# A change to a kernel

A Trainium2 kernel in raw Bass. Each change is traced through the code before it is run; then its result is given, and at the end why.

## The inputs

The reference program's inputs, by name, type and shape:

~~~text
x: float32 [8, 128, 512]
ctx_4096: float32 [8, 128, 512]
L0_attn_Wqk_w: float32 [128, 512]
L0_attn_Wqk_b: float32 [128]
L0_attn_Wv_w: float32 [64, 512]
L0_attn_Wv_b: float32 [64]
L0_attn_Wo_w: float32 [512, 64]
L0_attn_Wo_b: float32 [512]
L0_ffn_W: float32 [512, 512]
L0_ffn_b: float32 [512]
L0_ffn_A: float32 [64, 512]
L0_ffn_B: float32 [512, 64]
L0_ffn_gate_w: float32 [4, 512]
L0_ffn_gate_b: float32 [4]
L1_attn_codes_attn: int32 [4, 512, 512]
L1_attn_scales_attn: float32 [4, 512, 8]
L1_attn_codes_gu: int32 [2, 1792, 512]
L1_attn_scales_gu: float32 [2, 1792, 8]
L1_attn_codes_down: int32 [512, 1792]
L1_attn_scales_down: float32 [512, 28]
L1_attn_lora_A_h: float32 [6, 16, 512]
L1_attn_lora_A_down: float32 [16, 1792]
L1_attn_lora_B_attn: float32 [4, 512, 16]
L1_attn_lora_B_gu: float32 [2, 1792, 16]
L1_attn_lora_B_down: float32 [512, 16]
L1_xattn_Wq: float32 [512, 512]
L1_xattn_bq: float32 [512]
L1_xattn_Wk: float32 [512, 512]
L1_xattn_bk: float32 [512]
L1_ffn_gate_t: int32 [1792, 512]
L1_ffn_up_t: int32 [1792, 512]
L1_ffn_down_t: int32 [512, 1792]
L1_ffn_gate_s: float32 [1792]
L1_ffn_up_s: float32 [1792]
L1_ffn_down_s: float32 [512]
~~~

## The kernel

This version passes the check below. Parts that the changes do not touch are left out, as marked.

~~~python
from contextlib import ExitStack
import numpy as np
import concourse.bass as bass
from concourse import mybir
F32 = mybir.dt.float32
F32R = mybir.dt.float32r
I32 = mybir.dt.int32
ALU = mybir.AluOpType
ACT = mybir.ActivationFunctionType
AX = mybir.AxisListType
P = 128
NT = 8
T = NT * P
D = 512
KD = D // P
FF = 1792
NF = FF // P
# ... lines 18 to 22 left out
NP, PC = 4, T // 4
# ... lines 24 to 28 left out
RG = 2 * R1
O_ROW = 64
# ... lines 31 to 33 left out
NB = D // BLOCK
CH = 1024
RING = 2
TG = T // 512
# ... lines 38 to 79 left out
assert PLAN_END[1] < 2 * C_DN and PLAN_END[2] <= 2 * C_DN + NF - 6 and PLAN_END[-1] == U_GU
# ... lines 81 to 91 left out
def decoder_kernel(nc, i, out):
    kq_dram = nc.dram_tensor("kq", (P, KD, T), F32, kind="Internal").ap()
    heads_dram = nc.dram_tensor("heads_rows", (P, T), F32, kind="Internal").ap()
    beta_dram = nc.dram_tensor("beta", (1, T), F32, kind="Internal").ap()
    ctx = ExitStack()
    with ctx:
        def sb(name, shape, dt=F32):
            return ctx.enter_context(nc.sbuf_tensor(name, shape, dt))
        def sem(name):
            return ctx.enter_context(nc.semaphore(name))
        x = sb("x", [P, NT, D])
        with nc.sbuf_tensor("heads", [P, KD, T], F32) as heads_m:
            pass
        xh = sb("xh", [P, KD, T], F32R)
        with nc.sbuf_tensor("project", [P, KD, T], F32) as project_m:
            pass
        xl = sb("xl", [P, KD, T], F32R)
        line = sb("line", [P, 6, CH])
        codes = sb("codes", [P, RING, CH], I32)
        scales = sb("scales", [P, RING, CH])
        with nc.sbuf_tensor("more_lines", [P, 2, CH], F32) as more_lines:
            pass
        wh = sb("wh", [P, 2, CH], F32R)
        with nc.sbuf_tensor("early_w", [P, 2 * CH], F32) as early_w:
            pass
        wl = sb("wl", [P, 2, CH], F32R)
# ... lines 118 to 121 left out
        with nc.sbuf_tensor("folded", [3 * RG, T], F32) as folded_m:
            pass
        th = sb("th", [3 * RG, T], F32R)
        ff_s = sb("ff_s", [P, 2, 2])
        arena = sb("arena", [P, NF * T])
        fold = sb("fold", [P, NF, D])
        rbuf = sb("rbuf", [P, 2, D])
        ident = sb("ident", [P, P])
        st = sb("st", [P, 2, 6])
        mv = sb("mv", [P, 2, 2])
        rstd = sb("rstd", [P, 2, 3])
        minus_half = sb("minus_half", [P, 1])
        small = sb("small", [P, 2, 32])
        gate_v = sb("gate_v", [P, 2, 16])
        lmT = sb("lmT", [P, 2, P])
        probT = lmT
        prob = sb("prob", [P, 2, P])
        qk_b = sb("qk_b", [P, 1])
        v_b = sb("v_b", [HA, 1])
        g_b = sb("g_b", [P, NR])
        q_b = sb("q_b", [P, KD])
        k_b = sb("k_b", [P, KD])
        wb = sb("wb", [P, 2 * KD + 1])
        ones = sb("ones", [1, P])
        ds = line[:, 5, 0:D]
        hT = arena[:, :].rearrange("p (f t) -> p f t", f=NF)
        def carve(memory, start, n):
            return memory[:, start:start + n], start + n
        at = 0
        wsum, at = carve(arena, at, KD * D)
        woT, at = carve(arena, at, KD * D)
        shared, at = carve(arena, at, KD * D)
        xT_at = at
        xT, at = carve(arena, at, KD * T)
        wo0, at = carve(arena, at, D)
        agT, at = carve(arena, at, KD * (RMAX + NR))
        bT0, at = carve(arena, at, D)
        wk3, at = carve(arena, at, D)
        bT_d, at = carve(arena, at, D)
        a_d, at = carve(arena, at, DT * P)
        assert at <= NF * T
        w_at = 0
        wst, w_at = carve(early_w, w_at, CH)
        qkvT, w_at = carve(early_w, w_at, KD * 3 * HA)
        s_qkv, w_at = carve(early_w, w_at, 3 * KD * NB)
        lm, w_at = carve(early_w, w_at, 2 * RMAX)
        assert w_at <= 2 * CH
        qkvT, lm = qkvT.rearrange("p (j c) -> p j c", j=KD), lm.rearrange("p (s c) -> p s c", s=2)
        wsum, woT, shared, xT, agT = (m.rearrange("p (j c) -> p j c", j=KD) for m in (wsum, woT, shared, xT, agT))
        w0T = mT = wq1 = shared
        wk1 = [m[:, 0:D] for m in (bT0, bT_d, a_d, wk3)]
        lora_l = wo0[0:O_ROW + R1, :]
        KQ_F, BETA_F, CTX_F = KD, KD + 1, NF
        kqT, at = carve(arena, 0, KD * T)
        beta, at = carve(arena, at, T)
        assert at <= xT_at
        ctx1, at = carve(arena, xT_at + KD * T, NT * D)
        assert at <= NF * T
        kqT = kqT.rearrange("p (j t) -> p j t", j=KD)
        ctx1 = ctx1.rearrange("p (b c) -> p b c", b=NT)
        fold_flat = fold[:, :, :].rearrange("p f c -> p (f c)")
        t_dn = fold_flat.bitcast(I32).rearrange("p (f c) -> p f c", f=NF)
        at = 0
        attT, at = carve(fold_flat, at, 2 * P)
        mz, at = carve(fold_flat, at, HG * P)
        q_aug, at = carve(fold_flat, at, 2 * HG * P)
        pT, at = carve(fold_flat, at, 2 * HEADS * P)
        inverse, at = carve(fold_flat, at, P)
        ones8, at = carve(fold_flat, at, HG * ROWG)
        aT_gu, at = carve(fold_flat, at, KD * 3 * RG)
        attT, mz, ones8 = attT.rearrange("p (s t) -> p s t", s=2), mz.rearrange("p (g t) -> p g t", g=HG), ones8.rearrange("p (g c) -> p g c", g=HG)
        q_aug, pT = q_aug.rearrange("p (s g t) -> p s g t", s=2, g=HG), pT.rearrange("p (s i g t) -> p s i g t", s=2, i=HI, g=HG)
        mz_max = mz.rearrange("p g (i r) -> p i g r", r=ROWG)[:, :, :, 0]
        qT, kT = heads_m[:, 0:HG, :], heads_m[:, HG:2 * HG, :]
        heads_rows = heads_dram.rearrange("(w g i e) t -> i e (w g) t", w=2, g=HG, i=HI)
        project_f = project_m[:, :, :].rearrange("p k t -> p (k t)")
        p_at = 0
        qk_st, p_at = carve(project_f, p_at, T)
        vT, p_at = carve(project_f, p_at, T)
        vx, p_at = carve(project_f, p_at, NT * HEADS * ROWG)
        vx = vx.rearrange("p (b g i c) -> p b g i c", b=NT, g=HG, i=HI)
        ctxT = project_f.rearrange("p (g j t) -> p g j t", g=TG, j=KD)
        h_at = 0
# ... lines 205 to 216 stand in the diff
        bank += [heads_ps[:, n, :] for n in range(4)]
        bank += [ctx.enter_context(nc.psum_tensor(f"bank{n}", [P, 512], F32)) for n in (6, 7)]
        head_scores = heads_ps[:, :, 0:HG * P].rearrange("p i (g t) -> p i g t", g=HG)
        max_T = heads_ps[:, HI - 1, HG * P:2 * HG * P].rearrange("p (g t) -> p g t", g=HG)
        QK_BANK, VT_BANK, V_BANK = (0, 1, 0, 0), (7, 6, 7, 7), 6
        def gate_bank(s, tg):
            return bank[4 * s + tg][:, :]
        def up_bank(s, tg):
            return bank[4 * s + TG + tg][:, :]
        def x_small(b, n):
            return small[:, b % 2, 4 * (b // 2 % 2) + n:4 * (b // 2 % 2) + n + 1]
        in_x = [sem(f"in_x{n}") for n in range(4)]
        in_qk, in_pb, in_sqkv, in_bias, in_xn, in_xl, in_wo0 = sem("in_qk"), sem("in_pb"), sem("in_sqkv"), sem("in_bias"), sem("in_xn"), sem("in_xl"), sem("in_wo0")
# ... lines 230 to 236 stand in the diff
        in_gu = [sem(f"in_gu{n}") for n in range(2)]
        in_ctx1, in_kq, in_wk, in_wq, in_ds = sem("in_context1"), sem("in_kq"), sem("in_wk"), sem("in_wq"), sem("in_ds")
        in_tgu = [sem(f"in_tgu{n}") for n in range(2)]
        in_ts = [sem(f"in_ts{n}") for n in range(2)]
        in_tdn = sem("in_tdn")
        q_blank, k_blank, v_blank = sem("q_blank"), sem("k_blank"), sem("v_blank")
        ident_ready = sem("ident_ready")
        dve_step = sem("dve_step")
        pool_step = sem("pool_step")
        lines_drawn, joined, scaled = sem("lines_drawn"), sem("joined"), sem("scaled")
        hi_ready, w_ready = sem("hi_ready"), sem("w_ready")
        b_hi, b_ready = sem("b_hi"), sem("b_ready")
        a_hi, a_ready, t_ps, t_hi, t_ready = sem("a_hi"), sem("a_ready"), sem("t_ps"), sem("t_hi"), sem("t_ready")
        fold_ready, fold_kept = sem("fold_ready"), sem("fold_kept")
        ln_stats, ln_rstd, ln_sum, ln_done = sem("ln_stats"), sem("ln_rstd"), sem("ln_sum"), sem("ln_done")
        xt_ps, xt_ready, xl_ready, x2_ps, x2_ready = (sem(n) for n in ("xt_ps", "xt_ready", "xl_ready", "x2_ps", "x2_ready"))
        qk_ps, v_ps, qk_ready, vT_ready, vt_ps, v_ready = (sem(n) for n in ("qk_ps", "v_ps", "qk_ready", "vT_ready", "vt_ps", "v_ready"))
        s_ps, max_ready, max_ps, aug_ready, sT_ps, p_ready = (sem(n) for n in ("s_ps", "max_ready", "max_ps", "aug_ready", "sT_ps", "p_ready"))
        pv_ps, att_ready, o_ps = sem("pv_ps"), sem("att_ready"), sem("o_ps")
        sim_ps, sim_max, sim_exp, sim_p, cx_ps = (sem(n) for n in ("sim_ps", "sim_max", "sim_exp", "sim_p", "cx_ps"))
        ag_ps, lm_ready, lm_ps, lmT_ready, f0_ps = (sem(n) for n in ("ag_ps", "lm_ready", "lm_ps", "lmT_ready", "f0_ps"))
        af_ps, af_added, m_ps, m_ready, x1_ps, x1_ready, x1_sum = (sem(n) for n in ("af_ps", "af_added", "m_ps", "m_ready", "x1_ps", "x1_ready", "x1_sum"))
        gate_ps, up_ps, sil_ready, h_ready = (sem(n) for n in ("gate_ps", "up_ps", "sil_ready", "h_ready"))
        dn_hi, dn_ready, hu_used, d_ps = sem("dn_hi"), sem("dn_ready"), sem("hu_used"), sem("d_ps")
        kw_ps, kw_ready, kc_ps, kq_ps, kq_ready, kb_ps, kb_ready, kb_out = (sem(n) for n in ("kw_ps", "kw_ready", "kc_ps", "kq_ps", "kq_ready", "kb_ps", "kb_ready", "kb_out"))
        x_ps, x_max, x_exp, xpT_ps, xpT_ready, xo_ps = (sem(n) for n in ("x_ps", "x_max", "x_exp", "xpT_ps", "xpT_ready", "xo_ps"))
        t_cast, t_gate_ps, t_up_ps, t_sil, t_h = (sem(n) for n in ("t_cast", "t_gate_ps", "t_up_ps", "t_sil", "t_h"))
        t_dhi, t_dw, t_dlo, t_used, t_d_ps = (sem(n) for n in ("t_dhi", "t_dw", "t_dlo", "t_used", "t_d_ps"))
        out_done = sem("out_done")
        sp_seen = sem("sp_seen")
        block = ctx.enter_context(nc.Block())
        def chunk_dmas(c):
            return 1 if c < C_O else 3
        def codes_landed(eng, c):
            eng.wait_ge(in_codes[c % RING], 16 * sum(chunk_dmas(n) for n in range(c % RING, c + 1, RING)))
        def gu_slot(s):
            return (C_GU + s) % RING
        def early_line(n):
            return line[:, n, :] if n < 6 else more_lines[:, n - 6, :]
        def lower(s):
            return line[:, LOWER[s], :]
        def upper(s):
            return line[:, UPPER[s], :]
        def staged(n):
            return line[:, STAGED[n % 2], :]
        @block.sync
        def _(sp):
            sp.dma_start(qkvT, i["qkvT"]).then_inc(in_qk, 16)
            def project_in(n):
                sp.dma_start(xT[:, :, n * PC:(n + 1) * PC], i["xT"][:, :, n * PC:(n + 1) * PC]).then_inc(in_x[n], 16)
            def first_codes(c):
                sp.dma_start(codes[:, c, :], i["c_qkv"][c]).then_inc(in_codes[c], 16)
            def rows_to_heads(n):
                t = slice(n * PC, (n + 1) * PC)
                sp.wait_ge(qk_ready, n + 1)
                sp.dma_start(heads_dram[:, t], qk_st[:, t]).then_inc(rows_out[n], 16)
                sp.wait_ge(rows_out[n], 16)
                for k in range(HI):
                    sp.dma_start(heads_m[k * ROWG + 1:k * ROWG + HK, :, t], heads_rows[k][:, :, t]).then_inc(in_heads[n], 16)
            project_in(0)
            sp.dma_start(qk_b[:, :], i["qk_b"]).then_inc(in_pb, 16)
            sp.dma_start(v_b[:, :], i["v_b"]).then_inc(in_pb, 16)
            first_codes(0)
            project_in(1)
            sp.dma_start(s_qkv[:, :], i["s_qkv"]).then_inc(in_sqkv, 16)
            sp.wait_ge(q_blank, 1)
            sp.wait_ge(k_blank, 1)
            rows_to_heads(0)
            project_in(2)
            rows_to_heads(1)
            project_in(3)
            first_codes(1)
            rows_to_heads(2)
            sp.dma_start(wo0[:, :], i["wo0"]).then_inc(in_wo0, 16)
            sp.dma_start(x[:, 0:NT // 2, :], i["x"][:, 0:NT // 2, :]).then_inc(in_xn, 16)
            for d in range(KD):
                sp.dma_start(wk1[d], i["wk1"][d]).then_inc(in_wk, 16)
            sp.dma_start(wq1, i["wq1"]).then_inc(in_wq, 16)
            rows_to_heads(3)
            sp.dma_start(x[:, NT // 2:NT, :], i["x"][:, NT // 2:NT, :]).then_inc(in_xl, 16)
            sp.dma_start(g_b[:, :], i["g_b"].partition_broadcast(P)).then_inc(in_bias, 16)
# ... lines 318 to 325 stand in the diff
                                (scaled, 1)):
                    sp.wait_ge(done, n * (c - RING + 1))
                    if not isinstance(c, int):
                        sp.sem_inc(sp_seen, 1)
            def scales_of(dst, src):
                for half in range(2):
                    yield dst[half * BLOCK:(half + 1) * BLOCK], src(half)
            def load_chunk(c):
                slot_free(c)
                done = in_codes[c % RING]
                if c < C_O:
                    sp.dma_start(codes[:, c % RING, :], i["c_qkv"][c]).then_inc(done, 16)
                else:
                    what, n = ("o", c - C_O) if c < C_DN else ("dn", c - C_DN)
                    sp.dma_start(codes[:, c % RING, :], i["c_" + what][n]).then_inc(done, 16)
                    for dst, s_src in scales_of(scales[:, c % RING, :], lambda half: i["s_" + what][n, half:half + 1, :]):
                        sp.dma_start(dst, s_src.partition_broadcast(BLOCK)).then_inc(done, 16)
            def context_T(g):
                sp.dma_start(ctxT[:, g, :, :], i["ctxT"][:, :, g * 512:(g + 1) * 512]).then_inc(in_ctxT[g], 16)
            load_chunk(RING)
            sp.wait_ge(rows_out[NP - 1], 16)
            sp.wait_ge(vt_ps, 2)
            context_T(0)
            for c in range(RING + 1, PLAN_END[0] // 2 + RING):
                load_chunk(c)
            def keys_out(n):
# ... lines 352 to 362 stand in the diff
            sp.dma_start(a_d[0:DQ_ROWS, :], i["a_d"]).then_inc(in_lora, 16)
# ... lines 364 to 375 stand in the diff
            for n in range(2):
                sp.wait_ge(kq_out[n], 16 * NT // 2)
            sp.dma_start(lora_r, i["lora_r"]).then_inc(in_lora, 16)
            for c in range(after_keys + NT // 2, C_GU):
                load_chunk(c)
            with sp.Fori(0, NF // 2) as n:
                for s in range(2):
                    j = 2 * n + s
                    slot = gu_slot(s)
                    slot_free(C_GU + j)
                    sp.wait_ge(b_ready, j + 1)
                    sp.sem_inc(sp_seen, 1)
                    sp.dma_start(codes[:, slot, :],
                                 i["c_gu"][bass.ds(j, 1), :, :].rearrange("o p c -> (o p) c")).then_inc(in_gu[s], 16)
                    for half in range(2):
                        sp.dma_start(scales[half * BLOCK:(half + 1) * BLOCK, slot, :],
                                     i["s_gu"][bass.ds(j, 1), half, :].partition_broadcast(BLOCK).rearrange("p o c -> p (o c)")).then_inc(in_gu[s], 16)
                    sp.dma_start(b_gu[:, s, :], i["b_gu"][bass.ds(j, 1), :, :].rearrange("o r c -> (o r) c")).then_inc(in_gu[s], 16)
            sp.wait_ge(kb_out, 16)
            for used, dst, src, done in ((KQ_F, kqT, kq_dram, in_kq), (BETA_F, beta[0:1, :], beta_dram, in_kq), (CTX_F, ctx1, i["ctx"], in_ctx1)):
                sp.wait_ge(dn_ready, NF + used)
                sp.dma_start(dst, src).then_inc(done, 16)
            sp.wait_ge(d_ps, NT)
            sp.dma_start(t_dn, i["t_dn"]).then_inc(in_tdn, 16)
            sp.wait_ge(joined, DQ * C_END)
            sp.dma_start(ds, i["ds"].partition_broadcast(P)).then_inc(in_ds, 16)
            sp.wait_ge(lines_drawn, len(DRAWN) * C_END)
            with sp.Fori(0, NF // 2) as n:
                for s in range(2):
                    j = 2 * n + s
                    sp.wait_ge(t_cast, j + 1)
                    sp.sem_inc(sp_seen, 1)
                    sp.dma_start(codes[:, s, :],
                                 i["t_gu"][bass.ds(j, 1), :, :].rearrange("o p c -> (o p) c")).then_inc(in_tgu[s], 16)
                    sp.wait_ge(t_h, 2 * j + 2)
                    sp.sem_inc(sp_seen, 1)
                    sp.dma_start(ff_s[:, s, :], i["ts_gu"][bass.ds(j, 1), :, :].rearrange("o p c -> (o p) c")).then_inc(in_ts[s], 16)
            for b in range(NT):
                sp.wait_ge(ln_done, 5 * NT + b + 1)
                sp.dma_start(out[b, :, :], x[:, b, :]).then_inc(out_done, 16)
            sp.wait_ge(out_done, 16 * NT)
        @block.tensor
        def _(pe):
            def transpose_tile(b, src, dst, done=xt_ps):
                for k in range(KD):
                    last = pe.transpose(dst[:, k * P:(k + 1) * P], src[:, k * P:(k + 1) * P], ident[:, :])
                last.then_inc(done, 1)
            def projection(n):
                if n == 0:
                    pe.wait_ge(in_qk, 16)
                pe.wait_ge(in_x[n], 16)
                if n >= 2:
                    pe.wait_ge(qk_ready, (0, 0, 1, 3)[n])
                    pe.wait_ge(vT_ready, (0, 0, 1, 3)[n])
                t = slice(n * PC, (n + 1) * PC)
                for k in range(KD):
                    last = pe.matmul(bank[QK_BANK[n]][:, 0:PC], qkvT[:, k, 0:2 * HA], xT[:, k, t], start=(k == 0), stop=(k == KD - 1))
                last.then_inc(qk_ps, 1)
                for k in range(KD):
                    last = pe.matmul(bank[VT_BANK[n]][0:HA, 0:PC], qkvT[:, k, 2 * HA:3 * HA], xT[:, k, t], start=(k == 0), stop=(k == KD - 1))
                last.then_inc(v_ps, 1)
            def v_rows(n):
                pe.wait_ge(vT_ready, 2 * n + 2)
                if n:
                    pe.wait_ge(v_ready, n)
                for b in range(4 * n, 4 * n + 4):
                    last = pe.transpose(bank[V_BANK][:, b % 4 * HA:(b % 4 + 1) * HA], vT[0:HA, b * P:(b + 1) * P], ident[0:HA, 0:HA])
                last.then_inc(vt_ps, 1)
            def scores(b):
                pe.wait_ge(in_heads[b // 2], 16 * HI)
                if b >= 1:
                    pe.wait_ge(p_ready, b)
                t = slice(b * P, (b + 1) * P)
                for g in range(HG):
                    for n in range(HI):
                        rows = slice(n * ROWG, n * ROWG + HK)
                        last = pe.matmul(head_scores[:, n, g, :], qT[rows, g, t], kT[rows, g, t], start=True, stop=True)
                last.then_inc(s_ps, 1)
            def max_rows(b):
                pe.wait_ge(max_ready, b + 1)
# ... lines 456 to 458 left out
            def scores_T(b):
# ... lines 460 to 465 left out
                last.then_inc(sT_ps, 1)
# ... lines 467 to 477 left out
            def o_proj(b):
                pe.wait_ge(att_ready, b + 1)
                if b == 0:
                    pe.wait_ge(in_wo0, 16)
                    pe.wait_ge(vT_ready, NP)
                else:
                    pe.wait_ge(ln_sum, b)
                pe.matmul(bank[7][:, :], attT[:, b % 2, :], wo0[:, :], start=True, stop=True).then_inc(o_ps, 1)
            def x_T(layer, b):
                pe.wait_ge(ln_done, layer * NT + b + 1)
                if layer or b:
                    pe.wait_ge(xt_ready, layer * NT + b)
                else:
                    pe.wait_ge(v_ready, 2)
                transpose_tile(b, x[:, b, :], bank[6])
            def key_step(n):
                c, d = divmod(n, KD)
                if n == 0:
                    pe.wait_ge(qk_ready, NP)
                    pe.wait_ge(in_wk, 16 * KD)
                    pe.wait_ge(in_wq, 16)
                elif d == 0:
                    pe.wait_ge(kw_ready, c)
                if c == KD and d == 0:
                    pe.wait_ge(in_bias, 16 * 3)
                if c < KD:
                    last = pe.matmul(bank[0][:, :], wk1[d][:, c * P:(c + 1) * P], wq1[:, d, :], start=(d == 0), stop=(d == KD - 1))
                elif c == KD:
                    last = pe.matmul(bank[0][0:1, :], k_b[:, d:d + 1], wq1[:, d, :], start=(d == 0), stop=(d == KD - 1))
                else:
                    last = pe.matmul(bank[0][0:1, :], q_b[:, d:d + 1], wk1[d], start=(d == 0), stop=(d == KD - 1))
                if d == KD - 1:
                    last.then_inc(kw_ps, 1)
            def key_columns():
                pe.wait_ge(kw_ready, KD + 2)
                for n in range(2):
                    for e in range(KD):
                        pe.matmul(bank[0][:, n * KD + e:n * KD + e + 1], folded[:, n, e * P:(e + 1) * P], ident[0:1, 0:1], start=True, stop=True)
                for d in range(KD):
                    last = pe.matmul(bank[0][0:1, 2 * KD:2 * KD + 1], q_b[:, d:d + 1], k_b[:, d:d + 1], start=(d == 0), stop=(d == KD - 1))
                last.then_inc(kc_ps, 1)
            projection(0)
            projection(1)
            pe.wait_ge(ident_ready, 1)
            scores(0)
            v_rows(0)
            for t in range(NT + 2):
                steps = range(KD * (t - 2), KD * (t - 1)) if 2 <= t < NT else ()
                if t < NT:
                    max_rows(t)
                if t == 0:
                    projection(2)
                for n in steps[0:1]:
                    key_step(n)
                if 1 <= t <= NT:
                    o_proj(t - 1)
                if t == 1:
                    v_rows(1)
                if t >= 2:
                    x_T(0, t - 2)
                if t < NT:
                    scores_T(t)
                if t == 0:
                    projection(3)
                for n in steps[1:2]:
                    key_step(n)
                if t < NT:
                    heads_out(t)
                if t + 1 < NT:
                    scores(t + 1)
                for n in steps[2:]:
                    key_step(n)
                if t == NT:
                    key_columns()
            def sims(b):
                pe.wait_ge(xt_ready, b + 1)
                if b % 4 == 0:
                    pe.wait_ge(in_ctxT[b // 4], 16)
                if b >= 2:
                    pe.wait_ge(sim_exp, b - 1)
                for k in range(KD):
                    last = pe.matmul(bank[2 + b % 2][:, 0:P], xT[:, k, b * P:(b + 1) * P], ctxT[:, b // 4, k, b % 4 * P:(b % 4 + 1) * P],
                                     start=(k == 0), stop=(k == KD - 1))
# ... lines 561 to 570 stand in the diff
                    pe.wait_ge(kw_ready, KD + 3)
                elif n >= 2:
                    pe.wait_ge(kq_ready, n - 1)
                if e == 0:
                    pe.wait_ge(in_ctxT[g], 16)
                for c in range(KD):
                    last = pe.matmul(bank[n % 2][:, :], kq_w[:, c, e * P:(e + 1) * P], ctxT[:, g, c, :], start=(c == 0), stop=(c == KD - 1))
                last.then_inc(kq_ps, 1)
            def key_bias(g):
                if g:
                    pe.wait_ge(kb_ready, g)
                for c in range(KD):
                    last = pe.matmul(bank[7][0:1, :], wb[:, KD + c:KD + c + 1], ctxT[:, g, c, :], start=(c == 0), stop=(c == KD - 1))
                last.then_inc(kb_ps, 1)
            pe.wait_ge(p_ready, NT)
            sims(0)
            for t in range(NT + 2):
                if 1 <= t <= NT:
                    context(t - 1)
                if t < NT:
                    keys(t)
                if t + 1 < NT:
                    sims(t + 1)
                if t >= 2:
                    x_T(1, t - 2)
                if t in (2, NT - 2):
                    key_bias(t // KD)
            def ranks(b):
                pe.wait_ge(xt_ready, NT + b + 1)
                if b == 0:
                    pe.wait_ge(in_ffn0, 48)
                    pe.wait_ge(kq_ready, NT)
                    pe.wait_ge(kb_ready, TG)
                if b >= 2:
                    pe.wait_ge(lmT_ready, b - 1)
                for k in range(KD):
                    last = pe.matmul(bank[b % 2][:, 0:RMAX + NR], xT[:, k, b * P:(b + 1) * P], agT[:, k, :],
                                     start=(k == 0), stop=(k == KD - 1))
                last.then_inc(ag_ps, 1)
            def ffn_W(b):
                if b >= 3:
                    pe.wait_ge(ln_sum, 2 * NT + b - 2)
                for k in range(KD):
                    pe.matmul(bank[FF_BANK[b % 3]][:, :], xT[:, k, b * P:(b + 1) * P], w0T[:, k, :], start=(k == 0), stop=False)
            def lora_T(b):
                pe.wait_ge(lm_ready, b + 1)
                pe.transpose(bank[b % 2][0:RMAX, P:2 * P], lm[:, b % 2, :], ident[:, :]).then_inc(lm_ps, 1)
            def lora_out(b):
                pe.wait_ge(lmT_ready, b + 1)
                pe.matmul(bank[FF_BANK[b % 3]][:, :], lmT[0:RMAX + 1, b % 2, :], bT0[0:RMAX + 1, :], start=False, stop=True).then_inc(f0_ps, 1)
            def attention_lora(n):
                if n == 0:
                    pe.wait_ge(in_lora, 16 * 4)
                    pe.wait_ge(ln_sum, 2 * NT)
                if n >= 2:
                    pe.wait_ge(af_added, n - 1)
                j = n % KD
                rows = slice(0, 3 * R1) if n < KD else slice(O_ROW, O_ROW + R1)
                pe.matmul(bank[4 + n % 2][:, :], lora_l[rows, j * P:(j + 1) * P], lora_r[rows, :], start=True, stop=True).then_inc(af_ps, 1)
            def attention_product(c):
                if c == 0:
                    pe.wait_ge(af_added, 2 * KD)
                if c >= 2:
                    pe.wait_ge(m_ready, c - 1)
                for j in range(KD):
                    last = pe.matmul(bank[4 + c % 2][:, :], wsum[:, j, c * P:(c + 1) * P], woT[:, j, :], start=(j == 0), stop=(j == KD - 1))
                last.then_inc(m_ps, 1)
            for t in range(NT + 2):
                if t < NT:
                    ranks(t)
                if 1 <= t <= NT:
                    lora_T(t - 1)
                if t < NT:
                    ffn_W(t)
                if t >= NT:
                    attention_product(2 * (t - NT))
                if t >= 2:
                    x_T(2, t - 2)
                if 1 <= t <= NT:
                    lora_out(t - 1)
# ... lines 651 to 706 left out
            def down_tile(half, s, ready, n, parts, first, last_one, done):
                for operand in ready:
                    pe.wait_ge(operand, n)
                for b in range(half * NT // 2, (half + 1) * NT // 2):
                    for p, (h, wp) in enumerate(parts):
                        last = pe.matmul(bank[b][:, :], h[:, s, b * P:(b + 1) * P], wp[:, s, 0:D],
# ... lines 713 to 746 left out
            def x_probT(b):
                pe.wait_ge(x_exp, b + 1)
                pe.transpose(bank[2 + b % 2][:, P:2 * P], prob[:, b % 2, :], ident[:, :]).then_inc(xpT_ps, 1)
# ... lines 750 to 802 left out
        def _(act):
# ... lines 804 to 874 left out
            def heads_exp(b):
                act.wait_ge(sT_ps, b + 1)
# ... lines 877 to 913 left out
            def sims_exp(b):
                act.wait_ge(sim_max, b + 1)
                if b >= 2:
                    act.wait_ge(cx_ps, b - 1)
                nc.scalar.activation(prob[:, b % 2, :], bank[2 + b % 2][:, 0:P], ACT.Exp, bias=small[:, b % 2, 0:1],
                                     scale=float(P) ** -0.5, accum_out=small[:, b % 2, 1:2]).then_inc(sim_exp, 1)
            sims_exp(0)
            for t in range(NT + 2):
# ... lines 922 to 934 left out
                if t in (3, NT - 1):
                    g = t // KD
                    act.wait_ge(kb_ps, g + 1)
                    nc.scalar.activation(beta_s[:, g * 512:(g + 1) * 512], bank[7][0:1, :], ACT.Identity, bias=wb[0:1, 2 * KD:2 * KD + 1]).then_inc(kb_ready, 1)
# ... lines 939 to 1017 left out
            def dn_hi_parts(half, s, j):
                hidden_hi(half, s, j, dn_hi)
                nc.scalar.activation(wh[:, s, 0:D], fold[:, bass.ds(j, 1), :].rearrange("p o c -> p (o c)"), ACT.Copy).then_inc(dn_hi, 1)
# ... lines 1021 to 1034 left out
            for t in range(NT + 4):
# ... lines 1036 to 1044 left out
                if t < NT:
# ... lines 1046 to 1048 left out
                    nc.scalar.activation(prob[:, t % 2, :], bank[2 + t % 2][:, 0:P], ACT.Exp, bias=x_small(t, 0),
                                         scale=float(D) ** -0.5, accum_out=x_small(t, 1)).then_inc(x_exp, 1)
# ... lines 1051 to 1065 left out
            def t_dn_parts(half, s, j):
                hidden_hi(half, s, j, t_dhi)
                nc.scalar.activation(wh[:, s, 0:D], t_dn[:, bass.ds(j, 1), :].rearrange("p o c -> p (o c)"), ACT.Copy).then_inc(t_dw, 1)
# ... lines 1069 to 1102 left out
        def _(dve):
# ... lines 1104 to 1137 left out
            def scale_chunk(c):
                if c >= C_O:
                    dst = woT[:, 2 * (c - C_O):2 * (c - C_O) + 2, :] if c < C_DN else fold[:, 2 * (c - C_DN):2 * (c - C_DN) + 2, :]
# ... lines 1141 to 1207 left out
            def augment(b):
                dve.wait_ge(max_ps, b + 1)
                if b >= 2:
                    dve.wait_ge(sT_ps, b - 1)
                nc.vector.tensor_tensor(q_aug[:, b % 2, :, :], qT[:, :, b * P:(b + 1) * P],
                                        max_T, ALU.add).then_inc(aug_ready, 1)
            def normalise_heads(b):
                dve.wait_ge(pv_ps, b + 1)
                link(nc.vector.reciprocal(inverse, bank[1][:, P:2 * P]))
                if b >= 2:
                    dve.wait_ge(o_ps, b - 1)
                nc.vector.tensor_tensor(attT[:, b % 2, :], bank[1][:, 0:P], inverse, ALU.mult).then_inc(att_ready, 1)
            def attention_norm(b):
                dve.wait_ge(o_ps, b + 1)
# ... lines 1222 to 1243 left out
            for t in range(NT + 1):
# ... lines 1245 to 1249 left out
                if t >= 1:
                    dve.wait_ge(cx_ps, t)
                    ln_head(NT + t - 1, plus(4 + (t - 1) % 2))
                if t < NT:
                    dve.wait_ge(sim_exp, t + 1)
                    link(nc.vector.reciprocal(small[:, s, 3:4], small[:, s, 1:2]))
                    nc.vector.tensor_scalar(prob[:, s, :], prob[:, s, :], small[:, s, 3:4], None, ALU.mult).then_inc(sim_p, 1)
# ... lines 1257 to 1355 left out
            for b in range(NT + 1):
# ... lines 1357 to 1385 left out
                for j in range(2 * b, min(2 * b + 2, NF)):
                    dve.wait_ge(fold_ready, j + 1)
                    dve.wait_ge(scaled, C_DN + j // 2 + 1)
                    nc.vector.tensor_tensor(fold[:, j, :], fold[:, j, :], bank[4 + j % 2][:, :], ALU.add).then_inc(fold_kept, 1)
# ... lines 1390 to 1421 left out
            def dn_low_parts(half, s, j):
# ... lines 1423 to 1425 left out
                nc.vector.tensor_tensor(wl[:, s, 0:D], fold[:, bass.ds(j, 1), :].rearrange("p o c -> p (o c)"),
                                        f32(wh[:, s, 0:D]), ALU.subtract).then_inc(dn_ready, 1)
# ... lines 1428 to 1450 left out
            def x_max_of(b):
# ... lines 1452 to 1454 left out
                nc.vector.tensor_scalar(x_small(b, 0), x_small(b, 2), -float(D) ** -0.5, None, ALU.mult).then_inc(x_max, 1)
# ... lines 1456 to 1508 left out
def layout(a):
# ... lines 1510 to 1513 left out
    x2, ctx2 = f["x"].reshape(T, D), f["ctx_4096"].reshape(T, D)
    wqk = f["L0_attn_Wqk_w"].reshape(HA, 2, D)
    qkv = np.concatenate([wqk[:, 0], wqk[:, 1], f["L0_attn_Wv_w"]])
    wo0 = np.zeros((P, D), np.float32)
    for h in range(HEADS):
        row = h % HI * ROWG + h // HI * ROWG // HG
        wo0[row:row + HD] = f["L0_attn_Wo_w"].T[h * HD:(h + 1) * HD]
# ... lines 1521 to 1527 left out
    lora_l, lora_r = np.zeros((O_ROW + R1, D), np.float32), np.zeros((O_ROW + R1, D), np.float32)
    lora_l[:3 * R1], lora_r[:3 * R1] = Ba[:3].transpose(0, 2, 1).reshape(3 * R1, D), A[:3].reshape(3 * R1, D)
    lora_l[O_ROW:], lora_r[O_ROW:] = A[3], Ba[3].T
# ... lines 1531 to 1534 left out
    a_d, bT_d = np.zeros((DQ_ROWS, DT * P), np.float32), np.zeros((DQ_ROWS, D), np.float32)
    for n in range(3):
        part = f["L1_attn_lora_A_down"][:, n * DT * P:(n + 1) * DT * P]
        a_d[n * QR:n * QR + R1, :part.shape[1]] = part
        bT_d[n * QR:n * QR + R1] = f["L1_attn_lora_B_down"].T
    def pairs(m):
        return c(m.reshape(-1, 2, *m.shape[1:]).transpose(0, 2, 1, 3).reshape(m.shape[0] // 2, m.shape[1], -1))
    return {
        "x": rows(x2), "xT": rows(c(x2.T)), "ctx": rows(ctx2), "ctxT": rows(c(ctx2.T)),
        "qkvT": rows(c(qkv.T)), "qk_b": c(f["L0_attn_Wqk_b"].reshape(HA, 2).T.reshape(P, 1)),
        "v_b": f["L0_attn_Wv_b"][:, None], "wo0": wo0,
        "w0T": rows(c(f["L0_ffn_W"].T)), "agT": rows(np.concatenate([f["L0_ffn_A"].T, f["L0_ffn_gate_w"].T], 1)),
        "bT0": np.concatenate([f["L0_ffn_B"].T, f["L0_ffn_b"][None]]), "g_b": f["L0_ffn_gate_b"][None],
        "c_qkv": pairs(ca[:3].reshape(3 * KD, P, D)), "c_o": pairs(ca[3].T.reshape(KD, P, D)),
        "s_qkv": c(sa[:3].reshape(3, KD, P, NB).transpose(2, 0, 1, 3).reshape(P, -1)),
        "s_o": pairs(sa[3].T.reshape(KD, 2, D)), "lora_l": lora_l, "lora_r": lora_r,
        "aT_gu": rows(np.tile(A[4:6].reshape(RG, D).T, 3)), "b_gu": b_gu, "a_d": a_d, "bT_d": bT_d,
        "c_gu": wide(f["L1_attn_codes_gu"][0], f["L1_attn_codes_gu"][1]),
        "s_gu": c(sgu.transpose(1, 4, 3, 0, 2).reshape(NF, 2, CH)),
        "c_dn": pairs(f["L1_attn_codes_down"].T.reshape(NF, P, D)), "s_dn": pairs(f["L1_attn_scales_down"].T.reshape(NF, 2, D)),
        "wk1": f["L1_xattn_Wk"].reshape(KD, P, D), "wq1": rows(f["L1_xattn_Wq"]),
        "q_b": c(f["L1_xattn_bq"].reshape(KD, P).T), "k_b": c(f["L1_xattn_bk"].reshape(KD, P).T),
        "t_gu": wide(f["L1_ffn_gate_t"], f["L1_ffn_up_t"]),
        "ts_gu": c(np.stack([f["L1_ffn_gate_s"], f["L1_ffn_up_s"]], 1).reshape(NF, P, 2)),
        "t_dn": rows(c(f["L1_ffn_down_t"].T)), "ds": f["L1_ffn_down_s"][None],
    }
def kernel(**inputs):
# ... lines 1562 to 1568 left out
    out = nc.dram_tensor("out", (NT, P, D), F32, kind="ExternalOutput").ap()
# ... lines 1570 to 1572 left out
~~~

## The check

Each version is built for the chip and then run in the instruction-level simulator with its race detector on. The run must end, and the outputs must be finite and agree with the reference within bounds. A version can fail by a data race, a semaphore race, a deadlock, NaN or inf, wrong values, a read of memory that it has not written, or a refusal by the build. The simulator fills memory that was never written with NaN and refuses most reads of bytes that still belong to an earlier tile.

## Change 1, to the kernel above

~~~diff
--- before.py
+++ after.py
@@ -205,12 +205,14 @@
         kq_s, h_at = carve(heads_m[:, :, :].rearrange("p k t -> p (k t)"), h_at, 2 * 512)
         lora_r, h_at = carve(heads_m[:, :, :].rearrange("p k t -> p (k t)"), h_at, D)
         kq_s, lora_r = kq_s.rearrange("p (s t) -> p s t", s=2), lora_r[0:O_ROW + R1, :]
-        beta_s = heads_m[0:1, KD - 1, :]
+        ctx_h, h_at = carve(heads_m[:, :, :].rearrange("p k t -> p (k t)"), h_at, 5 * D)
+        assert h_at <= KD * T
+        beta_s = folded_m[0:1, :]
         folded = folded_m[0:1, :].rearrange("p (n e) -> p n e", n=2)
         KQ_F0, CTX_SLOT = NF - 6, NF - 2
         assert at <= KQ_F0 * D
         kq_w = fold[:, KQ_F0:KQ_F0 + KD, :]
-        ctx_r = fold[:, CTX_SLOT:NF, :]
+        ctx_r = [fold[:, CTX_SLOT + n, :] for n in range(2)] + [ctx_h[:, n * D:(n + 1) * D] for n in range(5)] + [early_w[:, CH:CH + D]]
         aT_gu = aT_gu.rearrange("p (j c) -> p j c", j=KD)
         bank = [ctx.enter_context(nc.psum_tensor(f"bank{n}", [P, 512], F32)) for n in range(2)]
         heads_ps = ctx.enter_context(nc.psum_tensor("bank2345", [P, 4, 512], F32))
@@ -230,7 +232,7 @@
         in_heads = [sem(f"in_heads{n}") for n in range(NP)]
         rows_out = [sem(f"rows_out{n}") for n in range(NP)]
         in_ffn0, in_lora, in_agu = sem("in_ffn0"), sem("in_lora"), sem("in_agu")
-        in_ctx = [sem(f"in_ctx{n}") for n in range(2)]
+        in_ctx = [sem(f"in_ctx{n}") for n in range(NT)]
         kq_out = [sem(f"kq_out{n}") for n in range(2)]
         in_ctxT = [sem(f"in_contextT{n}") for n in range(TG)]
         in_codes = [sem(f"in_codes{n}") for n in range(RING)]
@@ -318,8 +320,10 @@
             sp.dma_start(q_b[:, :], i["q_b"]).then_inc(in_bias, 16)
             sp.dma_start(k_b[:, :], i["k_b"]).then_inc(in_bias, 16)
             sp.dma_start(aT_gu, i["aT_gu"]).then_inc(in_agu, 16)
-            for n in range(2):
-                sp.dma_start(ctx_r[:, n, :], i["ctx"][:, n, :]).then_inc(in_ctx[n], 16)
+            def context_in(b):
+                sp.dma_start(ctx_r[b], i["ctx"][:, b, :]).then_inc(in_ctx[b], 16)
+            for b in (0, 1, NT - 1):
+                context_in(b)
             sp.dma_start(agT, i["agT"]).then_inc(in_ffn0, 16)
             def slot_free(c):
                 for done, n in ((lines_drawn, len(DRAWN)),
@@ -352,11 +356,16 @@
                 g, e = divmod(n, KD)
                 sp.wait_ge(kq_ready, n + 1)
                 sp.dma_start(kq_dram[:, e, g * 512:(g + 1) * 512], kq_s[:, n % 2, :]).then_inc(kq_out[n % 2], 16)
-            sp.wait_ge(o_ps, NT)
-            sp.dma_start(lora_l, i["lora_l"]).then_inc(in_lora, 16)
+            sp.wait_ge(sT_ps, NT)
+            for b in range(2, 4):
+                context_in(b)
             sp.wait_ge(pv_ps, NT)
             context_T(1)
             load_chunk(PLAN_END[0] // 2 + RING)
+            for b in range(4, NT - 1):
+                context_in(b)
+            sp.wait_ge(o_ps, NT)
+            sp.dma_start(lora_l, i["lora_l"]).then_inc(in_lora, 16)
             sp.wait_ge(kw_ps, KD + 2)
             sp.dma_start(w0T, i["w0T"]).then_inc(in_ffn0, 16)
             sp.dma_start(bT0[0:RMAX + 1, :], i["bT0"]).then_inc(in_ffn0, 16)
@@ -364,12 +373,9 @@
             sp.dma_start(bT_d[0:DQ_ROWS, :], i["bT_d"]).then_inc(in_lora, 16)
             after_keys = PLAN_END[0] // 2 + RING + 1
             for t in range(NT):
+                keys_out(t)
                 if t % 2 == 0:
                     load_chunk(after_keys + t // 2)
-                if 1 <= t < NT - 1:
-                    sp.wait_ge(cx_ps, t)
-                    sp.dma_start(ctx_r[:, (t + 1) % 2, :], i["ctx"][:, t + 1, :]).then_inc(in_ctx[(t + 1) % 2], 16)
-                keys_out(t)
             for g in range(TG):
                 sp.wait_ge(kb_ready, g + 1)
             sp.dma_start(beta_dram, beta_s).then_inc(kb_out, 16)
@@ -561,10 +567,10 @@
                 last.then_inc(sim_ps, 1)
             def context(b):
                 pe.wait_ge(sim_p, b + 1)
-                pe.wait_ge(in_ctx[b % 2], 16 * (b // 2 + 1))
+                pe.wait_ge(in_ctx[b], 16)
                 if b >= 2:
                     pe.wait_ge(ln_sum, NT + b - 1)
-                pe.matmul(bank[4 + b % 2][:, :], prob[:, b % 2, :], ctx_r[:, b % 2, :], start=True, stop=True).then_inc(cx_ps, 1)
+                pe.matmul(bank[4 + b % 2][:, :], prob[:, b % 2, :], ctx_r[b], start=True, stop=True).then_inc(cx_ps, 1)
             def keys(n):
                 g, e = divmod(n, KD)
                 if n == 0:
~~~

### Trace

1. Hunks in order.
- Carves: `ctx_h` of 5*D is added to `heads_m`; `beta_s` moves from `heads_m` to `folded_m[0:1, :]`; `ctx_r` becomes a list of eight tiles (two in `fold`, five in `ctx_h`, one in `early_w[:, CH:CH + D]`).
- `in_ctx` grows from 2 to NT = 8 semaphores.
- sync: context tiles 0, 1 and 7 are loaded right after `aT_gu`.
- sync: `context_in(2..3)` after `sT_ps` NT; `context_in(4..6)` after `load_chunk`; the `o_ps` wait and the `lora_l` load move down.
- sync: the key loop puts `keys_out(t)` before `load_chunk` and loses its `cx_ps` wait and reloads.
- tensor: `context(b)` waits `in_ctx[b]` for 16 and reads `ctx_r[b]`.

2. Sizes. `kq_s` takes 0..1024 of the flattened `heads_m`, `lora_r` takes 1024..1536, and `ctx_h` takes 1536..4096. KD*T = 4*1024 = 4096, so `assert h_at <= KD * T` holds with equality. Every `ctx_r[b]` is [128, 512], matching the moving operand of the matmul: 128 contraction rows and 512 columns in one bank. The indices are Python ints, so a list works.

3. Do tiles 2 to 6 overwrite live heads? `qT` and `kT` cover `heads_m`, and tile 2 lies at 1536..2048 while tile 6 ends at 4096. Readers are `scores(b)` on the tensor queue, `scores_T(b)`, and `augment(b)` on the vector engine. For b = 7, `scores(7)` is issued at t = 6, ahead of `scores_T(7)` at t = 7. `sp.wait_ge(sT_ps, NT)` therefore covers the tensor reads, since the Trainium skill says matmuls complete in program order. The body of `scores_T` is left out; its `aug_ready` wait is not printed. That it consumes `q_aug`, which `augment` produces, makes the vector reads older too, as far as the printed lines show. `context_in(4..6)` follows the same wait on the same queue.

4. `beta_s` in `folded_m`. Row 0 also holds `folded`, read in `key_columns` at t = NT of the first tensor loop. `key_bias(0)` is issued later on that queue, and the write of `beta_s` waits `kb_ps`, so the old contents are dead. The later owner is `th`. Formerly `beta_s` lay in row KD-1 of the memory of `xh`, which the up-path must fill before any `t_ps` product that feeds `th`. The line that orders an `xh` write after the `beta_dram` DMA is among those left out, but an order that covered the former bytes also covers `th`, which is derived from `xh`. No fault shows here.

5. `fold` slots 12 and 13. Tiles 0 and 1 are loaded there once, where earlier all eight passed through. The `fold_flat` carves end at or below KQ_F0*D = slot 8, and `kq_w` takes 8..11. The last reader is now `context(1)`, earlier than before, so the later `scale_chunk` writes get more room.

6. Semaphore counts. Each `in_ctx[b]` receives one DMA of 16, and `pe.wait_ge(in_ctx[b], 16)` asks for the full count. No two DMAs share one. `in_lora` still collects four increments of 16 (`lora_l`, `a_d`, `bT_d`, `lora_r`) before `attention_lora(0)` waits for 64; the move of `lora_l` changes only their order. `lora_l` overlays `wo0`, and `sp.wait_ge(o_ps, NT)` still stands immediately in front of it.

7. Could the new sync order block? At t = 0 `keys_out(0)` waits `kq_ready` 1, which needs `keys(0)`, which needs `ctxT[0]` and `kw_ready`, none of which depends on `load_chunk(after_keys)` through a printed line. At t = 4 `keys_out(4)` waits `kq_ready` 5; the slot for that copy was issued out at t = 2. At t = 6 the chunk delayed is `after_keys + 3`. `after_keys` is PLAN_END[0]//2 + 3, so the codes run ahead of the work. Where the vector engine places its chunk steps is left out, so the pace cannot be counted fully. The removed `cx_ps` wait only protected slot reuse, which is gone. For t = 7 the loop does only `keys_out(7)`. Nothing printed closes a cycle.

8. Tile 7: which bytes lie at `early_w[:, CH:CH + D]`? `wst` takes 0..1024. `qkvT` takes KD*3*HA columns from 1024. HA follows from `qk_b`, reshaped from (HA, 2) to (P, 1): HA = 64, so `qkvT` is 4*192 = 768 columns, 1024..1792. `s_qkv` starts at 1792. Tile 7 at 1024..1536 thus overwrites `qkvT`, with k = 0 at 1024..1216, k = 1 at 1216..1408 and the first 128 columns of k = 2.

9. Who still reads `qkvT` when `context_in(7)` is issued? In `projection(n)` the QK matmuls read `qkvT[:, k, 0:2 * HA]` and increment `qk_ps`; after them the V matmuls read `qkvT[:, k, 2 * HA:3 * HA]` and increment `v_ps`. For n = 3 the V matmuls read 1152..1216 (k = 0) and 1344..1408 (k = 1), both inside tile 7; k = 2 reads 1536..1600, just outside.

10. What does the sync queue wait for before it? The last relevant waits are in `rows_to_heads(3)`: `sp.wait_ge(qk_ready, n + 1)` with n + 1 = 4, then `sp.wait_ge(rows_out[n], 16)` for a DMA that reads `qk_st`. Then come `x`, `g_b`, `q_b`, `k_b` and `aT_gu` without a wait, and then `for b in (0, 1, NT - 1): context_in(b)`. `qk_ready` 4 says that `qk_st` is written, which needs `qk_ps` 4, attached to the last QK matmul. The four V matmuls stand after that on the tensor queue, so an order up to `qk_ps` 4 says nothing of them.

11. Is there another path from `v_ps` 4 or `vT_ready` 4 to this DMA? `sp.wait_ge(vt_ps, 2)` would give one, because `v_rows(1)` waits `vT_ready` 4, but it stands after `load_chunk(RING)`, later on the queue than `context_in(7)`. `slot_free` is also later. Tensor-side waits such as `pe.wait_ge(vT_ready, NP)` in `o_proj(0)` do not reach sync. The evacuation code is left out; it would help if the engine raising `qk_ready` the fourth time had first waited for `v_ps` 4. The printed `projection` produces QK first, and its separate `qk_ready` and `vT_ready` counters give no sign of that. Time is in favour of the reads, with a 2 µs DMA round trip between, but elapsed time is not an order. The DMA write and the V reads are unordered.

12. Later use of the same bytes: `wl` overlays `early_w` and is written for the up-path after `context(7)` has fed the layer norm (`cx_ps` 8). That end closes.

13. Weighing. Tiles 2 to 6, `beta_s` and the semaphore counts come out clean, and no cycle is visible. The early load of tile 7 over `qkvT` lacks an order against the V matmuls of `projection(3)`. The simulated values would likely be right, so the race detector should be the first to object. The remaining doubt is the unseen evacuation order. The forecast is a data race.

Verdict before the run: it fails with a data race (chance of passing: 25 in 100).

### Result

The version failed with a data race.

~~~text
RaceCondition: Single-core race (core 0)
WRITE(early_w) without proper synchronization with prior op READ(early_w) which is PE instruction #51, but this WRITE is only synchronized with PE instructions through #50. The current op is SDMA packets on HWDGE queue of SP (qSPDynamicHW) engines 0,1,2,3,4,5,6,7,8,9,10,11,12,13,14,15 (#44 on engine 0).
Prior Instruction I-422 :  PE Matmult out=[dt.float32@bank7_set:[[512, 64], [1, 256]]] in=[dt.float32@arena_set+6912:[[14336, 128], [1, 256]], dt.float32@early_w_set+1152:[[2048, 128], [1, 64]]] start_tensor_calc=True stop_tensor_calc=False tile_size=(128, 64) tile_position=(0, 0) 
Current Instruction I-106 :  SP DMACopy out=[dt.float32@early_w_set+1024:[[2048, 128], [1, 512]]] in=[dt.float32@in_ctx_set+3584:[[4096, 128], [1, 512]]] queue=qSPDynamicHW mode=Copy oob_is_err=True cce_op=AluOpType.bypass single_packet=False ant_dge_precooked=True  update:S[in_ctx7]+=16
~~~

## Trying a fix

Steps 8 to 11 found it. PE instruction #51 is the k = 0 V matmul of `projection(3)`, reading `early_w` from 1152; the tile 7 write from 1024 is ordered only through #50, the last QK matmul. Sync needs `v_ps` at NP before `context_in(NT - 1)`.

~~~diff
--- before.py
+++ after.py
@@ -323,4 +323,5 @@
             def context_in(b):
                 sp.dma_start(ctx_r[b], i["ctx"][:, b, :]).then_inc(in_ctx[b], 16)
+            sp.wait_ge(v_ps, NP)
             for b in (0, 1, NT - 1):
                 context_in(b)
~~~

`v_ps` reaches NP at the last V matmul of `projection(3)`, so every read of `qkvT` is then complete. That matmul follows the QK group which `rows_to_heads(3)` already needs, and waits for nothing later on sync, so no cycle arises. The count is the final one, so no later increment races. The remaining risk is a second fault behind this one: the new order of `keys_out(t)` and `load_chunk`, or the left-out users of `th`. Chance of passing: 80 in 100.

The patched version passed the check.

The pass confirms the order and shows, in the simulator, that the new sync order does not block; the patched version was not run on a chip. `sp.wait_ge(v_ps, NP)` cures the fault. Standing before the loop, it also holds tiles 0 and 1, which do not touch `qkvT`, and all later sync work. A wait in front of `context_in(NT - 1)` alone would spare those two. No part of the change is lost.

## Why change 1 failed

The deciding rule is that an overwrite must be ordered behind every earlier read. It comes from the message and agrees with the Trainium skill's overview, by which engines synchronise only through semaphores. Before the change no context tile was loaded into `early_w`; all eight passed through `fold`. A chip could load overwritten V weights if the tensor queue stalled there; the DMA round trip waited for in between (`rows_out[3]`) makes that unlikely (not run).

The trace in hindsight. Steps 8 to 11 decided it and hold. Recounted, the 768 columns, 1152..1216 and 1344..1408, k = 2 just outside, and the 4096 fit are right. Step 6 is wrong in one clause, which did not bear on the verdict: moving `lora_l` does not change the order of the four `in_lora` loads. It is still issued before `a_d`, `bT_d` and `lora_r`, and only its place among the other loads on the sync queue changes. The message settles step 11's doubt: the unseen evacuation gave no order past the last QK matmul. The passing run of the patched version settles, for the simulator, that tiles 2 to 6, `beta_s` and the key loop hold. Step 3 leaned on the unprinted body of `scores_T`, step 4 on an unprinted `xh` order, step 7 on unprinted chunk placement, and step 12 on the unprinted first write of `wl`.

To carry over. When a load is moved into bytes that an earlier operand still occupies, list every instruction that reads the operand and check that the waits in front of the load, directly or through another engine, order it after all of them, and not only after a sibling product issued before the last.
